# A change to a kernel

A Trainium2 kernel in Tile for eight cores. Each change is traced through the code before it is run; then its result is given, and at the end why.

## The inputs

From the reference program:

~~~python
kernel_name = 'mk_adj_preln_d1_adj_r2_1a02b4'
_drawn_inputs = setup_float32
def setup_float32(seed: int=0):
    np.random.seed(seed)
    _w = jnp.asarray
    def _rec_inputs():
        import jax
        import jax.numpy as jnp
        _gk = jax.random.key(0)
        x = -0.0002928 + 1 * jax.random.normal(jax.random.fold_in(_gk, 1), (16, 512, 256), jnp.float32)
        _a = jax.random.bernoulli(jax.random.fold_in(_gk, 2), 0.03125, (512, 512))
        _a = jnp.logical_or(_a, jnp.swapaxes(_a, -1, -2))
        _a = jnp.logical_or(_a, jnp.eye(512, dtype=bool))
        _af = _a.astype(jnp.float32)
        adj = _af
        return (x, adj)
    x, adj = _rec_inputs()
    def _L0_gnn_setup():
        import jax, jax.numpy as jnp
        import numpy as np
        B, N, D, H = (4, 1024, 256, 8)
        HD = D // H
        key = jax.random.key(0)
        ks = jax.random.split(key, 10)
        x = jax.random.normal(ks[0], (B, N, D), dtype=jnp.float32)
        adj = (jax.random.uniform(ks[1], (N, N)) < 0.1).astype(jnp.float32)
        s = 1.0 / np.sqrt(D)
        Wq = jax.random.normal(ks[2], (D, D), dtype=jnp.float32) * s
        Wk = jax.random.normal(ks[3], (D, D), dtype=jnp.float32) * s
        Wv = jax.random.normal(ks[4], (D, D), dtype=jnp.float32) * s
        Wo = jax.random.normal(ks[5], (D, D), dtype=jnp.float32) * s
        bq = jnp.zeros((D,), jnp.float32)
        bk = jnp.zeros((D,), jnp.float32)
        bv = jnp.zeros((D,), jnp.float32)
        bo = jnp.zeros((D,), jnp.float32)
        return {'x': x, 'adj': adj, 'Wq': Wq, 'bq': bq, 'Wk': Wk, 'bk': bk, 'Wv': Wv, 'bv': bv, 'Wo': Wo, 'bo': bo}
    _L0_gnn_all = _L0_gnn_setup()
    _L0_gnn_in = {k: v for k, v in _L0_gnn_all.items() if k in ('Wq', 'bq', 'Wk', 'bk', 'Wv', 'bv', 'Wo', 'bo')}
    del _L0_gnn_all
    return {'x': x, 'adj': adj, 'L0_gnn_Wq': _L0_gnn_in['Wq'], 'L0_gnn_bq': _L0_gnn_in['bq'], 'L0_gnn_Wk': _L0_gnn_in['Wk'], 'L0_gnn_bk': _L0_gnn_in['bk'], 'L0_gnn_Wv': _L0_gnn_in['Wv'], 'L0_gnn_bv': _L0_gnn_in['bv'], 'L0_gnn_Wo': _L0_gnn_in['Wo'], 'L0_gnn_bo': _L0_gnn_in['bo']}
def setup_float32(seed=0):
    import zlib
    import numpy as np
    out = dict(_drawn_inputs(seed))
    spreads = {'L0_gnn_bq': (0.0, 0.8),
     'L0_gnn_bk': (0.0, 0.8),
     'L0_gnn_bv': (0.0, 0.1),
     'L0_gnn_bo': (0.0, 0.1)}
    factors = {}
    for name, (base, spread) in spreads.items():
        noise = np.random.default_rng([zlib.crc32(name.encode()), seed]).standard_normal(out[name].shape)
        drawn = base * np.exp(spread * noise) if base else spread * noise
        out[name] = jnp.asarray(drawn.astype(out[name].dtype))
    for name, factor in factors.items():
        out[name] = (out[name] * factor).astype(out[name].dtype)
    return out
def setup_inputs():
    return {k: jnp.asarray(v).astype(jnp.bfloat16) for k, v in setup_float32(0).items()}
~~~

## The kernel

This version passes the check below.

~~~python
import math
from collections import defaultdict
from contextlib import ExitStack
import concourse.bass as bass
import concourse.tile as tile
from concourse import masks, mybir
from concourse.libnrt import (
    PhysicalAddress,
    get_dma_mask_from_physical,
    logical_to_physical_core_id,
)
BF16 = mybir.dt.bfloat16
F32 = mybir.dt.float32
ACT = mybir.ActivationFunctionType
ALU = mybir.AluOpType
ENG = mybir.EngineType
NB, N, D, H, HD = 2, 512, 256, 8, 32
SCALE = 1.0 / math.sqrt(HD)
EPS = 1e-5
CHUNKS = [(0, 0, 2), (0, 2, 2), (1, 0, 2), (1, 2, 1), (1, 3, 1)]
POOL_MASKS = {1, 3, 8, 11}
PE_MASKS = {5, 7, 10, 13, 31, 30}
def input_shard_spec():
    return {"x": (("core_a", "core_b", "hbm"), None, None)}
def bcast(ap, axis, n):
    shape = list(ap.shape)
    return ap.unsqueeze(axis).broadcast_to([*shape[:axis], n, *shape[axis:]])
def root_of(arm):
    phys = logical_to_physical_core_id(arm.logical - arm.logical % 8, arm.node_id_4)
    return phys, PhysicalAddress.from_phys(phys, node_id=arm.node_id_4)
def kernel(tc: tile.TileContext, ins: dict, outs: list) -> None:
    nc = tc.nc
    x, adj = ins["x"], ins["adj"]
    out = outs[0]
    with (
        tc.sbuf_pool(name="const", bufs=1) as cp,
        tc.sbuf_pool(name="work", bufs=1) as wp,
        tc.psum_pool(name="ps", bufs=3) as ps,
        tc.psum_pool(name="acc", bufs=1) as pacc,
        ExitStack() as order,
    ):
        order.enter_context(tc.manual_schedule(engines={ENG.PE, ENG.Activation, ENG.DVE, ENG.Pool}))
        nc.scalar.preload_act_table_set("natural_log_exp_and_others")
        xs = cp.tile([128, NB, 4, D], BF16, name="xs")
        w = {}
        for k in ("q", "k", "v", "o"):
            w[k] = cp.tile([128, 2, D], BF16, name="w" + k)
        brow = cp.tile([6, 128], BF16, name="brow")
        bob = cp.tile([128, D], BF16, name="bob")
        adjs = cp.tile([128, 4, N], BF16, name="adjs")
        xv = x[:, :, :].rearrange("b (p t) f -> b p t f", t=4)
        av_ = adj[:, :].rearrange("(p t) k -> p t k", t=4)
        def load_w(eng, k):
            eng.dma_start(out=w[k][:], in_=ins["L0_gnn_W" + k][:, :].rearrange("(c p) e -> p c e", p=128))
        def load_b(eng, i, k):
            eng.dma_start(out=brow[2 * i : 2 * i + 2, :], in_=ins["L0_gnn_b" + k][:].rearrange("(c p) -> c p", p=128))
        nc.sync.dma_start(out=xs[:, 0, 0:2], in_=xv[0, :, 0:2])
        nc.sync.dma_start(out=xs[:, 0, 2:4], in_=xv[0, :, 2:4])
        load_w(nc.sync, "q")
        load_w(nc.sync, "k")
        for i, k in enumerate(("q", "k", "v")):
            load_b(nc.sync, i, k)
        nc.sync.dma_start(out=adjs[:, 0:2], in_=av_[:, 0:2])
        load_w(nc.sync, "v")
        nc.sync.dma_start(out=xs[:, 1], in_=xv[1])
        nc.sync.dma_start(out=adjs[:, 2:4], in_=av_[:, 2:4])
        load_w(nc.sync, "o")
        nc.sync.dma_start(out=bob[:], in_=ins["L0_gnn_bo"][:].unsqueeze(0).broadcast_to([128, D]))
        junk = cp.tile([128, N], BF16, name="junk")
        nc.vector.memset(junk[:], 0.0)
        epst = cp.tile([128, 1], F32, name="epst")
        nc.vector.memset(epst[:], EPS)
        ident = cp.tile([128, 128], BF16, name="ident")
        masks.make_identity(nc, ident[:])
        ones = cp.tile([128, 32], BF16, name="ones")
        nc.vector.memset(ones[:], 1.0)
        qT = cp.tile([128, 2, NB, N], BF16, name="qT")
        kT = cp.tile([128, 2, NB, N], BF16, name="kT")
        vv = cp.tile([128, NB, 4, D], BF16, name="vv")
        adjT = cp.tile([128, 4, N], BF16, name="adjT")
        negT = cp.tile([128, 4, N], BF16, name="negT")
        hT = cp.tile([128, NB, 2, N], BF16, name="hT")
        h = cp.tile([128, NB, 4, D], BF16, name="h")
        st = cp.tile([128, NB, 4, 6], F32, name="st")
        mv = cp.tile([128, NB, 4, 2], F32, name="mv")
        rstd = cp.tile([128, NB, 4], F32, name="rstd")
        bcol = cp.tile([128, 6], F32, name="bcol")
        bvc = cp.tile([128, 2], BF16, name="bvc")
        bo2 = cp.tile([128, D], F32, name="bo2")
        xb = cp.tile([128, NB, 4, D], F32, name="xb")
        recv = cp.tile([128, 8, NB * 4, D], BF16, name="recv")
        yall = cp.tile([128, NB * 4, D], BF16, name="yall")
        def slot(name, shape, dt=F32):
            return ps.tile(shape, dt, tag="s", name=name)
        def ln_stats(b, t):
            nc.vector.bn_stats(out=st[:, b, t, :], in_=xs[:, b, t, :])
            nc.vector.bn_aggr(out=mv[:, b, t, :], in_=st[:, b, t, :])
        def ln_rstd(b, t0, n):
            r = rstd[:, b, t0 : t0 + n]
            nc.scalar.activation(out=r, in_=mv[:, b, t0 : t0 + n, 1], func=ACT.Ln, bias=epst[:], scale=1.0)
            nc.scalar.activation(out=r, in_=r, func=ACT.Exp, scale=-0.5)
        def ln_apply(eng, b, t):
            eng.tensor_scalar(
                out=h[:, b, t, :], in0=xs[:, b, t, :], scalar1=mv[:, b, t, 0:1], scalar2=rstd[:, b, t : t + 1],
                op0=ALU.subtract, op1=ALU.mult,
            )
        def h_transpose(b, g):
            pt = slot("pt", [128, 2, 256], BF16)
            for i in range(2):
                for c in range(2):
                    nc.tensor.transpose(
                        pt[:, c, i * 128 : (i + 1) * 128], h[:, b, 2 * g + i, c * 128 : (c + 1) * 128], ident[:]
                    )
            return pt
        def hsl(b, g):
            return hT[:, b, :, g * 256 : (g + 1) * 256]
        def proj(b, g, which):
            p = slot("pqk", [128, len(which), 2, 256])
            for i, k in enumerate(which):
                for t in range(2):
                    for c in range(2):
                        nc.tensor.matmul(
                            p[:, i, t, :], w[k][:, c, t * 128 : (t + 1) * 128], hT[:, b, c, g * 256 : (g + 1) * 256],
                            start=c == 0, stop=c == 1,
                        )
            return p
        def evac(eng, b, g, k, t, p):
            dst = (qT if k == "q" else kT)[:, t, b, g * 256 : (g + 1) * 256]
            col = bcol[:, (0 if k == "q" else 2) + t : (1 if k == "q" else 3) + t]
            if eng is nc.scalar:
                nc.scalar.activation(out=dst, in_=p, func=ACT.Identity, bias=col)
            else:
                nc.vector.tensor_scalar_add(dst, p, col)
        def v_proj(b, g):
            p = slot("pv", [128, 2, D])
            for i in range(2):
                t = 2 * g + i
                for c in range(2):
                    nc.tensor.matmul(
                        p[:, i, :], hT[:, b, c, t * 128 : (t + 1) * 128], w["v"][:, c, :], start=c == 0, stop=c == 1
                    )
            nc.vector.tensor_copy(vv[:, b, 2 * g : 2 * g + 2], p[:])
        def adj_transpose(g, kts):
            p = slot("pa", [128, len(kts), 256], BF16)
            for i, kt in enumerate(kts):
                for j in range(2):
                    nc.tensor.transpose(p[:, i, j * 128 : (j + 1) * 128], adjs[:, 2 * g + j, kt::4], ident[:])
            sl = (slice(None), slice(kts[0], kts[-1] + 1), slice(g * 256, (g + 1) * 256))
            nc.vector.tensor_copy(adjT[sl], p[:])
        def neg_mask(eng, kt, g):
            sl = (slice(None), kt, slice(g * 256, (g + 1) * 256))
            eng.tensor_scalar(
                out=negT[sl], in0=adjT[sl], scalar1=-1.0, scalar2=1e9, op0=ALU.add, op1=ALU.mult
            )
        slots = []
        first, last = {}, {}
        for c, (b, t0, nt) in enumerate(CHUNKS):
            first[c] = len(slots)
            nk = 2 // nt
            slots += [(c, (k0, nk), jp) for k0 in range(0, 4, nk) for jp in range(2)]
            last[c] = len(slots) - 1
        S, P, ACC = {}, {}, {}
        done = defaultdict(int)
        def geometry(i):
            c, (k0, nk), jp = slots[i]
            b, t0, nt = CHUNKS[c]
            return c, b, k0, nk, jp, t0 * 128, nt * 128
        def scores(i):
            c, b, k0, nk, jp, q0, qn = geometry(i)
            s = slot("s", [128, 2, 2, nk, qn])
            pem = i in PE_MASKS
            if pem:
                for a in range(2):
                    nc.tensor.matmul(
                        s[:, a], ident[:], bcast(negT[:, k0 : k0 + nk, q0 : q0 + qn], 1, 2),
                        start=True, stop=False, skip_group_check=True,
                    )
            for e in range(nk):
                for t in range(2):
                    for a in range(2):
                        j = 2 * jp + a
                        nc.tensor.matmul(
                            s[:, a, t, e, :],
                            kT[32 * j : 32 * j + 32, t, b, (k0 + e) * 128 : (k0 + e + 1) * 128],
                            qT[32 * j : 32 * j + 32, t, b, q0 : q0 + qn],
                            start=not pem, stop=True, skip_group_check=pem,
                        )
            S[i] = s
        def exps(i):
            c, b, k0, nk, jp, q0, qn = geometry(i)
            p = wp.tile([128, 2, 2, nk, qn], BF16, tag="p", bufs=8, name="p")
            nc.scalar.activation(out=p[:], in_=S.pop(i)[:], func=ACT.Exp, scale=SCALE)
            P[i] = p
        def mask(i):
            if i in PE_MASKS:
                return
            c, b, k0, nk, jp, q0, qn = geometry(i)
            eng = nc.gpsimd if i in POOL_MASKS else nc.vector
            pv = P[i][:].rearrange("k a t e q -> k (a t) e q")
            eng.tensor_tensor(out=pv, in0=pv, in1=bcast(adjT[:, k0 : k0 + nk, q0 : q0 + qn], 1, 4), op=ALU.mult)
        def attend(i):
            c, b, k0, nk, jp, q0, qn = geometry(i)
            if c not in ACC:
                ACC[c] = (pacc.tile([128, 2, qn], F32, tag="av", name="av"), pacc.tile([128, 2, qn], F32, tag="sm", name="sm"))
            av, sm = ACC[c]
            p = P.pop(i)
            for e in range(nk):
                for t in range(2):
                    for a in range(2):
                        j = 2 * jp + a
                        done[c, j, "v"] += 1
                        nc.tensor.matmul(
                            av[32 * j : 32 * j + 32, t, :],
                            vv[:, b, k0 + e, (4 * t + j) * 32 : (4 * t + j) * 32 + 32],
                            p[:, a, t, e, :],
                            start=done[c, j, "v"] == 1, stop=done[c, j, "v"] >= 7, skip_group_check=True,
                        )
                for a in range(2):
                    j = 2 * jp + a
                    done[c, j, "s"] += 1
                    nc.tensor.matmul(
                        sm[32 * j : 32 * j + 32, :, :], ones[:], p[:, a, :, e, :],
                        start=done[c, j, "s"] == 1, stop=done[c, j, "s"] == 4,
                    )
        AT = {}
        def normalize(c):
            qn = CHUNKS[c][2] * 128
            av, sm = ACC[c]
            rs = wp.tile([128, 2, qn], F32, tag="rs", bufs=2, name="rs")
            nc.scalar.activation(out=rs[:], in_=sm[:], func=ACT.Ln)
            nc.scalar.activation(out=rs[:], in_=rs[:], func=ACT.Exp, scale=-1.0)
            at = wp.tile([128, 2, qn], BF16, tag="at", bufs=2, name="at")
            nc.vector.tensor_tensor(out=at[:], in0=av[:], in1=rs[:], op=ALU.mult)
            AT[c] = at
        def project_out(c):
            b, t0, nt = CHUNKS[c]
            at = AT[c]
            yp = slot("yp", [128, nt, D])
            for i in range(nt):
                for t in range(2):
                    nc.tensor.matmul(
                        yp[:, i, :], at[:, t, i * 128 : (i + 1) * 128], w["o"][:, t, :], start=t == 0, stop=t == 1
                    )
            nc.vector.tensor_tensor(
                out=yall[:, 4 * b + t0 : 4 * b + t0 + nt], in0=yp[:], in1=xb[:, b, t0 : t0 + nt, :], op=ALU.add
            )
        def residual_bias():
            pbo = slot("pbo", [128, D])
            for c in range(2):
                nc.tensor.matmul(
                    pbo[:], bvc[:, c : c + 1].broadcast_to([128, 128]), w["o"][:, c, :], start=c == 0, stop=c == 1
                )
            nc.vector.tensor_tensor(out=bo2[:], in0=pbo[:], in1=bob[:], op=ALU.add)
        def residual(b, g):
            nc.gpsimd.tensor_tensor(
                out=xb[:, b, 2 * g : 2 * g + 2], in0=xs[:, b, 2 * g : 2 * g + 2], in1=bcast(bo2[:], 1, 2), op=ALU.add
            )
        warm = slot("warm", [128, 2, N])
        for i in range(8):
            nc.tensor.matmul(warm[:, 0, :], junk[:, :128], junk[:], start=True, stop=True)
        ln_stats(0, 0)
        ln_stats(0, 1)
        ln_rstd(0, 0, 2)
        ln_stats(0, 2)
        ln_apply(nc.vector, 0, 0)
        ln_apply(nc.vector, 0, 1)
        ln_stats(0, 3)
        ln_rstd(0, 2, 2)
        pt0 = h_transpose(0, 0)
        nc.scalar.activation(out=hsl(0, 0)[:, 0], in_=pt0[:, 0], func=ACT.Relu)
        nc.vector.tensor_scalar_max(hsl(0, 0)[:, 1], pt0[:, 1], 0.0)
        ln_apply(nc.vector, 0, 2)
        ln_apply(nc.vector, 0, 3)
        pb = slot("pb", [128, 6], BF16)
        nc.tensor.transpose(pb[:], brow[:], ident[:6, :6])
        nc.vector.tensor_copy(bcol[:], pb[:])
        p0 = proj(0, 0, "qk")
        for t in range(2):
            evac(nc.scalar, 0, 0, "q", t, p0[:, 0, t])
            evac(nc.vector, 0, 0, "k", t, p0[:, 1, t])
        pt1 = h_transpose(0, 1)
        nc.vector.tensor_scalar_max(hsl(0, 1), pt1[:], 0.0)
        scores(0)
        adj_transpose(0, [0, 1])
        scores(1)
        side = defaultdict(list)
        def at_step(i, fn, *args):
            side[i].append((fn, args))
        def k_half1():
            p = proj(0, 1, "k")
            for t in range(2):
                evac(nc.vector, 0, 1, "k", t, p[:, 0, t])
        def q_half1():
            p = proj(0, 1, "q")
            for t in range(2):
                evac(nc.vector, 0, 1, "q", t, p[:, 0, t])
        def h1(g):
            pt = h_transpose(1, g)
            nc.vector.tensor_scalar_max(hsl(1, g), pt[:], 0.0)
        def proj1(g, k):
            p = proj(1, g, k)
            for t in range(2):
                evac(nc.vector, 1, g, k, t, p[:, 0, t])
        at_step(0, k_half1)
        at_step(0, v_proj, 0, 0)
        at_step(1, v_proj, 0, 1)
        at_step(1, adj_transpose, 0, [2, 3])
        at_step(2, neg_mask, nc.vector, 2, 0)
        at_step(2, neg_mask, nc.vector, 3, 0)
        at_step(4, q_half1)
        at_step(4, adj_transpose, 1, [0, 1])
        at_step(5, adj_transpose, 1, [2, 3])
        at_step(6, nc.vector.tensor_copy, bvc[:], bcol[:, 4:6])
        at_step(6, residual_bias)
        at_step(6, neg_mask, nc.vector, 1, 1)
        at_step(6, residual, 0, 0)
        at_step(6, residual, 0, 1)
        at_step(7, ln_stats, 1, 0)
        at_step(7, ln_stats, 1, 1)
        at_step(8, neg_mask, nc.vector, 2, 1)
        at_step(8, ln_stats, 1, 2)
        at_step(8, ln_stats, 1, 3)
        at_step(8, ln_rstd, 1, 0, 4)
        for t in range(4):
            at_step(9, ln_apply, nc.gpsimd, 1, t)
        at_step(11, h1, 0)
        at_step(12, h1, 1)
        at_step(12, proj1, 0, "q")
        at_step(12, proj1, 0, "k")
        at_step(13, proj1, 1, "k")
        at_step(13, v_proj, 1, 0)
        at_step(14, neg_mask, nc.gpsimd, 3, 1)
        at_step(14, v_proj, 1, 1)
        at_step(17, proj1, 1, "q")
        at_step(15, residual, 1, 0)
        at_step(15, residual, 1, 1)
        n = len(slots)
        due = defaultdict(list)
        for i, (c, kt, jp) in enumerate(slots):
            lag = 3 if i in POOL_MASKS else 1
            when = i + lag
            if c:
                when = max(when, first[c] + (3 if CHUNKS[c][2] == 2 else 2))
            due[when].append(i)
        norm_at = {last[c] + 2: c for c in range(len(CHUNKS))}
        out_at = {last[c] + 3: c for c in range(len(CHUNKS))}
        for i in range(n + 4):
            if i + 2 < n:
                scores(i + 2)
            if i < n:
                exps(i)
            if i in norm_at:
                normalize(norm_at[i])
            if i < n:
                mask(i)
            for k in due[i]:
                attend(k)
            if i in out_at:
                project_out(out_at[i])
            for fn, args in side[i]:
                fn(*args)
        order.close()
        ov = out[:, :, :].rearrange("(r b) (p t) f -> p r b t f", b=NB, t=4)
        with tc.collective(
            replica_groups=[list(range(8))], shared_outs=[recv[:]], sems=len(CHUNKS)
        ) as cc:
            for arm in tc.SwitchCoreId([ENG.Pool, ENG.SP]):
                rank = arm.logical % 8
                rphys, rpa = root_of(arm)
                if rank:
                    em = get_dma_mask_from_physical(int(arm) % 128, rphys)
                    for c, (b, t0, nt) in enumerate(CHUNKS):
                        u = 4 * b + t0
                        cc.remote_dma(
                            recv[:, rank, u : u + nt, :].rearrange("p t f -> p (t f)"),
                            yall[:, u : u + nt, :].rearrange("p t f -> p (t f)"),
                            remote_sem=cc.sems[c], pid=rpa.pnc, routing_id=rpa.rid, dma_engine_mask=em,
                        )
                else:
                    cc.wait_entry_barrier(synchronizes=[recv[:]])
                    base = arm.logical
                    total = sum(
                        bin(get_dma_mask_from_physical(logical_to_physical_core_id(base + r, arm.node_id_4), rphys)).count("1")
                        for r in range(1, 8)
                    )
                    for c, (b, t0, nt) in enumerate(CHUNKS):
                        u = 4 * b + t0
                        nc.sync.dma_start(out=ov[:, 0, b, t0 : t0 + nt, :], in_=yall[:, u : u + nt, :])
                        cc.wait_inc(cc.sems[c], total, acquire=[recv[:, :, u : u + nt, :]])
                        nc.sync.dma_start(out=ov[:, 1:8, b, t0 : t0 + nt, :], in_=recv[:, 1:8, u : u + nt, :])
~~~

## The check

Each version is built for the chip and then run in the instruction-level simulator with its race detector on. The run must end, and the outputs must be finite and agree with the reference within bounds. A version can fail by a data race, a semaphore race, a deadlock, NaN or inf, wrong values, a read of memory that it has not written, or a refusal by the build. The simulator fills memory that was never written with NaN and refuses most reads of bytes that still belong to an earlier tile. Tile gives a tile its slot at its first write; tiles of one tag take their slots in the order in which the code first writes them, while other ready work may be reordered; a deadlock over slots is found when the kernel is built. The race detector takes semaphore waits and drains, with what follows from them, as order. Queue order serves between TensorE's matmuls and transposes, except in the row-tile case below; on another engine it does not order a compute instruction's write after an earlier compute instruction's read, whatever the distance. It also counts as data races, when nothing orders them, two engines on one PSUM bank and 32-partition quadrant, reads included; two matmuls from different row tiles of one tiling mode into one bank and quadrant; and two Pool instructions in which different Q7 cores both read or both write the same 16 partitions, the cores being counted from each operand's start partition. A wait on an engine's compute instruction covers its earlier compute instructions. Most reads of SBUF or PSUM bytes last written under another tensor's name are refused, padding included.

## Change 1, to the kernel above

~~~diff
--- before.py
+++ after.py
@@ -18,8 +18,8 @@
 SCALE = 1.0 / math.sqrt(HD)
 EPS = 1e-5
 CHUNKS = [(0, 0, 2), (0, 2, 2), (1, 0, 2), (1, 2, 1), (1, 3, 1)]
-POOL_MASKS = {1, 3, 8, 11}
-PE_MASKS = {5, 7, 10, 13, 31, 30}
+POOL_MASKS = {1, 3, 8, 12, 14}
+PE_MASKS = {4, 5, 10, 11, 26, 27, 30, 31}
 def input_shard_spec():
     return {"x": (("core_a", "core_b", "hbm"), None, None)}
 def bcast(ap, axis, n):
@@ -35,7 +35,8 @@
     with (
         tc.sbuf_pool(name="const", bufs=1) as cp,
         tc.sbuf_pool(name="work", bufs=1) as wp,
-        tc.psum_pool(name="ps", bufs=3) as ps,
+        tc.psum_pool(name="ps", bufs=2) as ps,
+        tc.psum_pool(name="aux", bufs=2) as pa,
         tc.psum_pool(name="acc", bufs=1) as pacc,
         ExitStack() as order,
     ):
@@ -92,61 +93,68 @@
         yall = cp.tile([128, NB * 4, D], BF16, name="yall")
         def slot(name, shape, dt=F32):
             return ps.tile(shape, dt, tag="s", name=name)
-        def ln_stats(b, t):
-            nc.vector.bn_stats(out=st[:, b, t, :], in_=xs[:, b, t, :])
-            nc.vector.bn_aggr(out=mv[:, b, t, :], in_=st[:, b, t, :])
+        def aux(name, shape, dt=F32):
+            return pa.tile(shape, dt, tag="x", name=name)
+        def acc(tag, name, shape, dt=F32):
+            return pacc.tile(shape, dt, tag=tag, name=name)
+        def ln_stats(b, t, n):
+            for i in range(t, t + n):
+                nc.vector.bn_stats(out=st[:, b, i, :], in_=xs[:, b, i, :])
+            for i in range(t, t + n):
+                nc.vector.bn_aggr(out=mv[:, b, i, :], in_=st[:, b, i, :])
         def ln_rstd(b, t0, n):
             r = rstd[:, b, t0 : t0 + n]
             nc.scalar.activation(out=r, in_=mv[:, b, t0 : t0 + n, 1], func=ACT.Ln, bias=epst[:], scale=1.0)
             nc.scalar.activation(out=r, in_=r, func=ACT.Exp, scale=-0.5)
-        def ln_apply(eng, b, t):
-            eng.tensor_scalar(
+        def ln_apply(b, t):
+            nc.vector.tensor_scalar(
                 out=h[:, b, t, :], in0=xs[:, b, t, :], scalar1=mv[:, b, t, 0:1], scalar2=rstd[:, b, t : t + 1],
                 op0=ALU.subtract, op1=ALU.mult,
             )
+        T = {}
         def h_transpose(b, g):
-            pt = slot("pt", [128, 2, 256], BF16)
+            T["h", b, g] = pt = aux("pt", [128, 2, 256], BF16)
             for i in range(2):
                 for c in range(2):
                     nc.tensor.transpose(
                         pt[:, c, i * 128 : (i + 1) * 128], h[:, b, 2 * g + i, c * 128 : (c + 1) * 128], ident[:]
                     )
-            return pt
-        def hsl(b, g):
-            return hT[:, b, :, g * 256 : (g + 1) * 256]
-        def proj(b, g, which):
-            p = slot("pqk", [128, len(which), 2, 256])
-            for i, k in enumerate(which):
-                for t in range(2):
-                    for c in range(2):
-                        nc.tensor.matmul(
-                            p[:, i, t, :], w[k][:, c, t * 128 : (t + 1) * 128], hT[:, b, c, g * 256 : (g + 1) * 256],
-                            start=c == 0, stop=c == 1,
-                        )
-            return p
-        def evac(eng, b, g, k, t, p):
-            dst = (qT if k == "q" else kT)[:, t, b, g * 256 : (g + 1) * 256]
-            col = bcol[:, (0 if k == "q" else 2) + t : (1 if k == "q" else 3) + t]
-            if eng is nc.scalar:
-                nc.scalar.activation(out=dst, in_=p, func=ACT.Identity, bias=col)
-            else:
-                nc.vector.tensor_scalar_add(dst, p, col)
+        def h_relu(b, g):
+            nc.vector.tensor_scalar_max(hT[:, b, :, g * 256 : (g + 1) * 256], T.pop(("h", b, g))[:], 0.0)
+        def proj(b, g, k, p=None):
+            T[k, b, g] = p = p or aux("pqk", [128, 2, 256])
+            for t in range(2):
+                for c in range(2):
+                    nc.tensor.matmul(
+                        p[:, t, :], w[k][:, c, t * 128 : (t + 1) * 128], hT[:, b, c, g * 256 : (g + 1) * 256],
+                        start=c == 0, stop=c == 1,
+                    )
+        def evac(eng, b, g, k):
+            p = T.pop((k, b, g))
+            for t in range(2):
+                dst = (qT if k == "q" else kT)[:, t, b, g * 256 : (g + 1) * 256]
+                i = (0 if k == "q" else 2) + t
+                if eng is nc.scalar:
+                    nc.scalar.activation(out=dst, in_=p[:, t], func=ACT.Identity, bias=bcol[:, i : i + 1])
+                else:
+                    nc.vector.tensor_scalar_add(dst, p[:, t], bcol[:, i : i + 1])
         def v_proj(b, g):
-            p = slot("pv", [128, 2, D])
+            T["v", b, g] = p = aux("pv", [128, 2, D])
             for i in range(2):
                 t = 2 * g + i
                 for c in range(2):
                     nc.tensor.matmul(
                         p[:, i, :], hT[:, b, c, t * 128 : (t + 1) * 128], w["v"][:, c, :], start=c == 0, stop=c == 1
                     )
-            nc.vector.tensor_copy(vv[:, b, 2 * g : 2 * g + 2], p[:])
-        def adj_transpose(g, kts):
-            p = slot("pa", [128, len(kts), 256], BF16)
-            for i, kt in enumerate(kts):
+        def v_evac(b, g):
+            nc.vector.tensor_copy(vv[:, b, 2 * g : 2 * g + 2], T.pop(("v", b, g))[:])
+        def adj_transpose(g, k0):
+            T["a", g, k0] = p = aux("pa", [128, 2, 256], BF16)
+            for i in range(2):
                 for j in range(2):
-                    nc.tensor.transpose(p[:, i, j * 128 : (j + 1) * 128], adjs[:, 2 * g + j, kt::4], ident[:])
-            sl = (slice(None), slice(kts[0], kts[-1] + 1), slice(g * 256, (g + 1) * 256))
-            nc.vector.tensor_copy(adjT[sl], p[:])
+                    nc.tensor.transpose(p[:, i, j * 128 : (j + 1) * 128], adjs[:, 2 * g + j, k0 + i :: 4], ident[:])
+        def adj_evac(g, k0):
+            nc.vector.tensor_copy(adjT[:, k0 : k0 + 2, g * 256 : (g + 1) * 256], T.pop(("a", g, k0))[:])
         def neg_mask(eng, kt, g):
             sl = (slice(None), kt, slice(g * 256, (g + 1) * 256))
             eng.tensor_scalar(
@@ -201,7 +209,11 @@
         def attend(i):
             c, b, k0, nk, jp, q0, qn = geometry(i)
             if c not in ACC:
-                ACC[c] = (pacc.tile([128, 2, qn], F32, tag="av", name="av"), pacc.tile([128, 2, qn], F32, tag="sm", name="sm"))
+                if qn == 256:
+                    ACC[c] = (acc("av", "av", [128, 2, qn])[:], acc("sm", "sm", [128, 2, qn])[:])
+                else:
+                    both = acc("av" if c % 2 else "sm", "avsm", [128, 4, qn])
+                    ACC[c] = (both[:, 0:2], both[:, 2:4])
             av, sm = ACC[c]
             p = P.pop(i)
             for e in range(nk):
@@ -220,145 +232,144 @@
                     done[c, j, "s"] += 1
                     nc.tensor.matmul(
                         sm[32 * j : 32 * j + 32, :, :], ones[:], p[:, a, :, e, :],
-                        start=done[c, j, "s"] == 1, stop=done[c, j, "s"] == 4,
+                        start=done[c, j, "s"] == 1 and qn == 256, stop=done[c, j, "s"] == 4, skip_group_check=True,
                     )
         AT = {}
         def normalize(c):
             qn = CHUNKS[c][2] * 128
             av, sm = ACC[c]
             rs = wp.tile([128, 2, qn], F32, tag="rs", bufs=2, name="rs")
-            nc.scalar.activation(out=rs[:], in_=sm[:], func=ACT.Ln)
+            nc.scalar.activation(out=rs[:], in_=sm, func=ACT.Ln)
             nc.scalar.activation(out=rs[:], in_=rs[:], func=ACT.Exp, scale=-1.0)
             at = wp.tile([128, 2, qn], BF16, tag="at", bufs=2, name="at")
-            nc.vector.tensor_tensor(out=at[:], in0=av[:], in1=rs[:], op=ALU.mult)
+            nc.vector.tensor_tensor(out=at[:], in0=av, in1=rs[:], op=ALU.mult)
             AT[c] = at
         def project_out(c):
             b, t0, nt = CHUNKS[c]
             at = AT[c]
-            yp = slot("yp", [128, nt, D])
+            T["y", c] = yp = aux("yp", [128, nt, D])
             for i in range(nt):
                 for t in range(2):
                     nc.tensor.matmul(
                         yp[:, i, :], at[:, t, i * 128 : (i + 1) * 128], w["o"][:, t, :], start=t == 0, stop=t == 1
                     )
+        def finish_y(c):
+            b, t0, nt = CHUNKS[c]
             nc.vector.tensor_tensor(
-                out=yall[:, 4 * b + t0 : 4 * b + t0 + nt], in0=yp[:], in1=xb[:, b, t0 : t0 + nt, :], op=ALU.add
+                out=yall[:, 4 * b + t0 : 4 * b + t0 + nt], in0=T.pop(("y", c))[:], in1=xb[:, b, t0 : t0 + nt, :], op=ALU.add
             )
-        def residual_bias():
-            pbo = slot("pbo", [128, D])
+        def bias_matmul():
+            T["bo"] = pbo = aux("pbo", [128, D])
             for c in range(2):
                 nc.tensor.matmul(
                     pbo[:], bvc[:, c : c + 1].broadcast_to([128, 128]), w["o"][:, c, :], start=c == 0, stop=c == 1
                 )
-            nc.vector.tensor_tensor(out=bo2[:], in0=pbo[:], in1=bob[:], op=ALU.add)
+        def bias_add():
+            nc.vector.tensor_tensor(out=bo2[:], in0=T.pop("bo")[:], in1=bob[:], op=ALU.add)
         def residual(b, g):
             nc.gpsimd.tensor_tensor(
                 out=xb[:, b, 2 * g : 2 * g + 2], in0=xs[:, b, 2 * g : 2 * g + 2], in1=bcast(bo2[:], 1, 2), op=ALU.add
             )
         warm = slot("warm", [128, 2, N])
-        for i in range(8):
+        for i in range(9):
             nc.tensor.matmul(warm[:, 0, :], junk[:, :128], junk[:], start=True, stop=True)
-        ln_stats(0, 0)
-        ln_stats(0, 1)
+        ln_stats(0, 0, 2)
         ln_rstd(0, 0, 2)
-        ln_stats(0, 2)
-        ln_apply(nc.vector, 0, 0)
-        ln_apply(nc.vector, 0, 1)
-        ln_stats(0, 3)
+        ln_stats(0, 2, 2)
+        ln_apply(0, 0)
+        ln_apply(0, 1)
+        pc = [aux(f"pt0{c}", [128, 256], BF16) for c in range(2)]
+        for c in range(2):
+            for i in range(2):
+                nc.tensor.transpose(pc[c][:, i * 128 : (i + 1) * 128], h[:, 0, i, c * 128 : (c + 1) * 128], ident[:])
         ln_rstd(0, 2, 2)
-        pt0 = h_transpose(0, 0)
-        nc.scalar.activation(out=hsl(0, 0)[:, 0], in_=pt0[:, 0], func=ACT.Relu)
-        nc.vector.tensor_scalar_max(hsl(0, 0)[:, 1], pt0[:, 1], 0.0)
-        ln_apply(nc.vector, 0, 2)
-        ln_apply(nc.vector, 0, 3)
+        nc.scalar.activation(out=hT[:, 0, 0, 0:256], in_=pc[0][:], func=ACT.Relu)
+        nc.vector.tensor_scalar_max(hT[:, 0, 1, 0:256], pc[1][:], 0.0)
         pb = slot("pb", [128, 6], BF16)
         nc.tensor.transpose(pb[:], brow[:], ident[:6, :6])
         nc.vector.tensor_copy(bcol[:], pb[:])
-        p0 = proj(0, 0, "qk")
-        for t in range(2):
-            evac(nc.scalar, 0, 0, "q", t, p0[:, 0, t])
-            evac(nc.vector, 0, 0, "k", t, p0[:, 1, t])
-        pt1 = h_transpose(0, 1)
-        nc.vector.tensor_scalar_max(hsl(0, 1), pt1[:], 0.0)
+        ln_apply(0, 2)
+        ln_apply(0, 3)
+        proj(0, 0, "q", acc("av", "pq0", [128, 2, 256]))
+        proj(0, 0, "k", acc("sm", "pk0", [128, 2, 256]))
+        evac(nc.scalar, 0, 0, "q")
+        evac(nc.vector, 0, 0, "k")
+        h_transpose(0, 1)
+        h_relu(0, 1)
+        adj_transpose(0, 0)
         scores(0)
-        adj_transpose(0, [0, 1])
-        scores(1)
-        side = defaultdict(list)
-        def at_step(i, fn, *args):
-            side[i].append((fn, args))
-        def k_half1():
-            p = proj(0, 1, "k")
-            for t in range(2):
-                evac(nc.vector, 0, 1, "k", t, p[:, 0, t])
-        def q_half1():
-            p = proj(0, 1, "q")
-            for t in range(2):
-                evac(nc.vector, 0, 1, "q", t, p[:, 0, t])
-        def h1(g):
-            pt = h_transpose(1, g)
-            nc.vector.tensor_scalar_max(hsl(1, g), pt[:], 0.0)
-        def proj1(g, k):
-            p = proj(1, g, k)
-            for t in range(2):
-                evac(nc.vector, 1, g, k, t, p[:, 0, t])
-        at_step(0, k_half1)
-        at_step(0, v_proj, 0, 0)
-        at_step(1, v_proj, 0, 1)
-        at_step(1, adj_transpose, 0, [2, 3])
-        at_step(2, neg_mask, nc.vector, 2, 0)
-        at_step(2, neg_mask, nc.vector, 3, 0)
-        at_step(4, q_half1)
-        at_step(4, adj_transpose, 1, [0, 1])
-        at_step(5, adj_transpose, 1, [2, 3])
-        at_step(6, nc.vector.tensor_copy, bvc[:], bcol[:, 4:6])
-        at_step(6, residual_bias)
-        at_step(6, neg_mask, nc.vector, 1, 1)
-        at_step(6, residual, 0, 0)
-        at_step(6, residual, 0, 1)
-        at_step(7, ln_stats, 1, 0)
-        at_step(7, ln_stats, 1, 1)
-        at_step(8, neg_mask, nc.vector, 2, 1)
-        at_step(8, ln_stats, 1, 2)
-        at_step(8, ln_stats, 1, 3)
-        at_step(8, ln_rstd, 1, 0, 4)
+        adj_evac(0, 0)
+        pe, ot = defaultdict(list), defaultdict(list)
+        def do(where, i, fn, *args):
+            where[i].append((fn, args))
+        do(pe, 0, proj, 0, 1, "k")
+        do(ot, 0, evac, nc.vector, 0, 1, "k")
+        do(pe, 0, v_proj, 0, 0)
+        do(ot, 1, v_evac, 0, 0)
+        do(pe, 1, v_proj, 0, 1)
+        do(ot, 2, v_evac, 0, 1)
+        do(pe, 1, adj_transpose, 0, 2)
+        do(ot, 2, adj_evac, 0, 2)
+        do(ot, 2, neg_mask, nc.vector, 2, 0)
+        do(ot, 3, ln_stats, 1, 0, 1)
+        do(pe, 3, proj, 0, 1, "q")
+        do(ot, 4, evac, nc.vector, 0, 1, "q")
+        do(pe, 3, adj_transpose, 1, 0)
+        do(ot, 4, adj_evac, 1, 0)
+        do(pe, 4, adj_transpose, 1, 2)
+        do(ot, 5, adj_evac, 1, 2)
+        do(ot, 5, neg_mask, nc.vector, 1, 1)
+        do(ot, 4, nc.vector.tensor_copy, bvc[:], bcol[:, 4:6])
+        do(pe, 5, bias_matmul)
+        do(ot, 5, ln_stats, 1, 1, 1)
+        do(ot, 6, bias_add)
+        do(ot, 6, residual, 0, 0)
+        do(ot, 6, residual, 0, 1)
+        do(ot, 7, ln_stats, 1, 2, 1)
+        do(ot, 8, ln_stats, 1, 3, 1)
+        do(ot, 9, ln_rstd, 1, 0, 4)
         for t in range(4):
-            at_step(9, ln_apply, nc.gpsimd, 1, t)
-        at_step(11, h1, 0)
-        at_step(12, h1, 1)
-        at_step(12, proj1, 0, "q")
-        at_step(12, proj1, 0, "k")
-        at_step(13, proj1, 1, "k")
-        at_step(13, v_proj, 1, 0)
-        at_step(14, neg_mask, nc.gpsimd, 3, 1)
-        at_step(14, v_proj, 1, 1)
-        at_step(17, proj1, 1, "q")
-        at_step(15, residual, 1, 0)
-        at_step(15, residual, 1, 1)
+            do(ot, 9 + t // 2, ln_apply, 1, t)
+        do(pe, 11, h_transpose, 1, 0)
+        do(ot, 11, h_relu, 1, 0)
+        do(pe, 12, h_transpose, 1, 1)
+        do(ot, 12, h_relu, 1, 1)
+        do(pe, 12, proj, 1, 0, "q")
+        do(ot, 13, evac, nc.vector, 1, 0, "q")
+        do(pe, 13, proj, 1, 0, "k")
+        do(ot, 14, evac, nc.vector, 1, 0, "k")
+        do(pe, 14, proj, 1, 1, "k")
+        do(ot, 15, evac, nc.vector, 1, 1, "k")
+        do(pe, 15, v_proj, 1, 0)
+        do(ot, 16, v_evac, 1, 0)
+        do(pe, 16, v_proj, 1, 1)
+        do(ot, 17, v_evac, 1, 1)
+        do(pe, 17, proj, 1, 1, "q")
+        do(ot, 18, evac, nc.vector, 1, 1, "q")
+        do(ot, 18, neg_mask, nc.vector, 2, 1)
+        do(ot, 18, neg_mask, nc.vector, 3, 1)
+        do(ot, 14, residual, 1, 0)
+        do(ot, 14, residual, 1, 1)
         n = len(slots)
         due = defaultdict(list)
-        for i, (c, kt, jp) in enumerate(slots):
-            lag = 3 if i in POOL_MASKS else 1
-            when = i + lag
-            if c:
-                when = max(when, first[c] + (3 if CHUNKS[c][2] == 2 else 2))
-            due[when].append(i)
-        norm_at = {last[c] + 2: c for c in range(len(CHUNKS))}
-        out_at = {last[c] + 3: c for c in range(len(CHUNKS))}
-        for i in range(n + 4):
-            if i + 2 < n:
-                scores(i + 2)
+        for i, (c, ks, jp) in enumerate(slots):
+            lag = 4 if i in POOL_MASKS else 1 if i in PE_MASKS else 2
+            due[max(i + lag, first[c] + 3 if c in (1, 2) else first[c] + 2 if c == 3 else 0)].append(i)
+        for c in range(len(CHUNKS)):
+            l = max(i for i in due if any(slots[k][0] == c for k in due[i]))
+            ot[l + 1].append((normalize, (c,)))
+            pe[l + 3].insert(0, (project_out, (c,)))
+            ot[l + 4].insert(0, (finish_y, (c,)))
+        for i in range(n + 8):
+            if i + 1 < n:
+                scores(i + 1)
+            for k in due[i]:
+                attend(k)
+            for fn, args in pe[i] + ot[i]:
+                fn(*args)
             if i < n:
                 exps(i)
-            if i in norm_at:
-                normalize(norm_at[i])
-            if i < n:
                 mask(i)
-            for k in due[i]:
-                attend(k)
-            if i in out_at:
-                project_out(out_at[i])
-            for fn, args in side[i]:
-                fn(*args)
         order.close()
         ov = out[:, :, :].rearrange("(r b) (p t) f -> p r b t f", b=NB, t=4)
         with tc.collective(
~~~

### Trace

1. The hunks in order.
   - Mask sets: `POOL_MASKS` becomes {1,3,8,12,14}; `PE_MASKS` becomes {4,5,10,11,26,27,30,31}.
   - Pools: `ps` goes from 3 to 2 buffers; a new pool `aux` (tag "x") has 2.
   - Helpers split the PE half from the evacuation half, passing tiles through dict `T`. `ln_stats` takes a count.
   - `attend`: 128-column chunks put `av` and `sm` in one tile `avsm`, tag "av" for c=3 and "sm" for c=4. The `sm` start flag is dropped there.
   - Output and bias are split into `project_out`/`finish_y` and `bias_matmul`/`bias_add`.
   - Prologue: nine warm matmuls, two `pt0` tiles, and the first q/k projections in acc tags "av" and "sm".
   - Main loop: `scores(i+1)`, attends, `pe[i]`, `ot[i]`, `exps(i)`, `mask(i)`, with new lags, over `n + 8` steps.

2. PSUM space. A score tile is 4·nk·qn·4 = 4096 B, two banks, and so is `warm`; two slots take 4 banks. Every "x" tile is at most 2·256·4 = 2048 B, so 2 banks. Tags "av" and "sm" take one bank each, and `[128,4,128]` F32 is exactly 2048 B. The total is 8 banks, which fits.

3. Slots: c0 is 0-7, c1 8-15, c2 16-23, c3 24-27, c4 28-31.
   - Due steps, c0: 0→2, 1→5, 2→4, 3→7, 4→5, 5→6, 6→8, 7→9.
   - c1 (floor 11): 8→12, 9→11, 10→11, 11→12, 12→16, 13→15, 14→18, 15→17.
   - c2 (floor 19): 16, 17→19, then 20..25. c3 (floor 26): 26, 27, 27, 28. c4: 30, 31, 31, 32.
   - Hence normalize runs at 10, 19, 26, 29, 33; project_out at 12, 21, 28, 31, 35; finish_y at 13, 22, 29, 32, 36. The loop reaches 39, so every chunk is finished.

4. Can the acc tiles deadlock? At step 19, `attend(16)` first writes c2's `av` and `sm` before `normalize(1)` is written in `ot[19]`, and each tag has one buffer.
   - PE stops there until ACT's Ln and DVE's multiply for c1 are done.
   - Those need c1's attends (last at 18) and, ahead of them on ACT and DVE, `exps(18)` and `mask(18)`. `scores(18)` was issued at step 17. Nothing there needs PE work at or behind `attend(16)`.
   - Step 26 repeats the pattern: `attend(24)` takes "av" before `normalize(2)`. The work ahead of normalize is `exps(25)` and `mask(25)`, with scores from step 24 and the last c2 attend at 25.
   - c4 takes "sm" at 30, long after 26. c1 starts at 11, after normalize at 10. The slot is given at the first write and the old tile's release needs only its own accessors, so no cycle forms.

5. Can the two "x" slots cycle?
   - Step 0 writes k and v00. Step 1 writes v01 (k evacuated in `ot[0]`), then `adj_transpose(0,2)`, which needs `v_evac(0,0)` from `ot[1]`. DVE has only `mask(0)` ahead, fed by `scores(0)` and `adj_evac(0,0)`. It closes.
   - Step 4: `adj_transpose(1,2)` waits for the q evacuation in `ot[4]`, whose projection was issued at step 3.
   - Step 12: y0, then pt(1,1), then proj q. The third needs `h_relu(1,1)` (`ot[12]`) or `finish_y(0)` (`ot[13]`); neither depends on proj q, as `finish_y` is inserted ahead of q's evac.
   - Step 13: proj k waits for `finish_y(0)` or q's evac, both fed earlier. Steps 14-17 hold two live tiles at most, with the earlier one evacuated first. No cycle.

6. Two score slots: `scores(i+1)` reuses the slot of `scores(i-1)`, whose exp was issued in step i-1. In the prologue `warm` and `pb` use the slots, and `pb` is copied before `scores(1)`. It closes.

7. Written bits in `avsm`. For c=3, slot 24, quadrant 0: `done[c, j, "v"] == 1` at t=0 is a start, which clears the 2 KiB bank on that quadrant, the `sm` columns included. The t=1 matmul finds clear bits and overwrites; then `sm[...]` without start overwrites columns 256-511 on clear bits. Does a later start clear them again? The v count runs 1 to 8 per j, so only once. M=32 at 32j touches one quadrant. The Trainium skill's PSUM page gives this exact idiom: first_mm on the first matmul of the bank and quadrant, disjoint columns. Slots 25-27 accumulate, with four e contributions per j in each of `av` and `sm`. The sums are right.

8. Bank conflicts in `avsm`: ACT reads `sm` by Ln, Exp follows, and DVE reads `av` only with `in1=rs[:]`, so the two reads are ordered through rs. All PE writes of c3 end at 28 and Ln reads them afterwards. In the prologue q and k lie in different banks, evacuated by ACT and DVE separately. `pt00` and `pt01` are separate tiles, hence separate banks.

9. Row tiles in scores: bank a always receives row tile 2·jp+a. `scores(i+2)` reuses the slot with the same jp, and an exp stands between. Full-row identity matmuls are of another tiling mode. Closed.

10. Who writes negT?
   - Slots 4 and 5 need kt=2, g=0: `ot[2]`, read at step 3.
   - Slots 10 and 11 need kt=1, g=1: `ot[5]`, after `adj_evac(1,0)` in `ot[4]`; read at 9.
   - Slots 26, 27, 30, 31 need kt 2:4 over columns 256:384 and 384:512: `neg_mask` 2 and 3 at `ot[18]`, read from 25. All covered.
   - adjT: kt 0-1 g0 in the prologue, kt 2-3 g0 at 2, g1 at 4 and 5; masks 6 and 8 come later.

11. q, k, v and h. `scores(4)` at step 3 needs k half 1 (`ot[0]`). `scores(8)` at 7 needs q from `ot[4]`. `scores(16)` at 15 needs q at 13 and k at 14. `scores(20)` at 19 needs k at 15; `scores(24)` at 23 needs q at 18. `attend(16)` at 19 reads vv from 16, and `attend(20)` at 22 from 17; `attend(4)` at 5 reads v01 from 2. h b1 is applied at 9-10 after stats at 3-8 and rstd at 9, and transposed at 11 and 12. bvc at 4, bias matmul at 5, bo2 at 6, xb before 13 and before 29.

12. SBUF rotation: `p` has 8 buffers and the longest lag is 4. `at` has 2: c2 at 26 after c0's use at 12, c3 at 29 after 21, c4 at 33 after 28. `rs` is read within its own normalize.

13. Operands. In masks and residuals Pool does only SBUF tensor_tensor over 128 partitions from start 0 on both sides, so each Q7 core keeps its own partitions. DVE takes one PSUM input in normalize, `bias_add` and `finish_y`. `p = p or aux(...)` keeps a passed tile. `hsl` is gone and unused. The `T` keys pushed and popped match, `("a", g, k0)` and `("y", c)` among them. The collective block is unchanged and every `yall` unit is written before it.

14. Weighing: the riskiest new accesses are the first writes at steps 19 and 26 into acc tags whose old tile is still to be read. They close because normalize's predecessors on ACT and DVE lie wholly before those PE writes. The shared `avsm` bank closes by the single start per quadrant. No fault was found; a pass is expected, with slot handling at build as the remaining doubt.

Verdict before the run: it passes the check (chance of passing: 86 in 100).

### Result

The version passed the check.

## Why change 1 passed

A near version read memory that it had not written, or went out of bounds:

~~~text
concourse.bass_interp.WorkerFailure: Worker process crashed during simulation: 1 (exit code 1), 2 (exit code 1), 3 (exit code 1), 4 (exit code 1), 5 (exit code 1), 6 (exit code 1), 7 (exit code 1), 8 (exit code 1)
Worker 1 raised RuntimeError: Attempt to read data for sbuf tensor negT_148 (id: 22) accessed memory that's partially uninitialized
(The other workers' errors are in this exception's `raised`, and on stderr.)
~~~

From that version to this one:

~~~diff
--- before.py
+++ after.py
@@ -347,4 +347,5 @@
         do(pe, 17, proj, 1, 1, "q")
         do(ot, 18, evac, nc.vector, 1, 1, "q")
+        do(ot, 18, neg_mask, nc.vector, 2, 1)
         do(ot, 18, neg_mask, nc.vector, 3, 1)
         do(ot, 14, residual, 1, 0)
~~~

The easiest place to break is the additive mask. `PE_MASKS` now holds 26, 27, 30 and 31, so `scores` feeds `bcast(negT[:, k0 : k0 + nk, q0 : q0 + qn], 1, 2)` to an identity matmul. For those slots k0 is 2 and nk is 2, with columns 256:384 for slots 26 and 27 and 384:512 for 30 and 31. Both key tiles, 2 and 3, must therefore be filled in the second column half.

Two lines do that: `do(ot, 18, neg_mask, nc.vector, 2, 1)` and its twin for tile 3. They come after `do(ot, 5, adj_evac, 1, 2)`, which supplies adjT, and before `scores(26)`, issued at step 25.

The near version lacks only the tile-2 line. `neg_mask` writes tile 2 for columns 0:256 only through `do(ot, 2, neg_mask, nc.vector, 2, 0)`, so half of each operand read by those slots has no writer. Its message names negT as "partially uninitialized"; the first such read is likely the one in `scores(26)`.

The deciding rule, that bytes must be written before they are read, comes from the check and the message. The matching of slots to tiles comes from the code.

On a chip. No chip run of this version is shown, and a pass in the simulator leaves that open.

The trace in hindsight. The forecast was right. Step 10 decided it: it lists each negT tile with its writer and first read, the very pair that the near version breaks. Step 7 is false where it says "Slots 25-27 accumulate": slot 25 has jp 1, so its first v matmuls for j 2 and j 3 carry start and open quadrants 2 and 3; only 26 and 27 accumulate throughout. Its conclusion stands, since each j still starts once and its v count runs 1 to 8. The pass settles the doubt left in step 14 about slot handling at build, and the acc tags at steps 19 and 26.

To carry over. When a change moves slots into a set that reads a precomputed mask tile, list for each moved slot the key tiles and column half it reads, and match each to a scheduled writer that comes earlier.
